# Storing the strand running sums to the prefix table step by step in `sum_strands`, with the store semaphores recounted

A Trainium2 kernel in raw Bass, reviewed for correctness before it was run.

## The reference

~~~python
import numpy as np
import jax
import jax.numpy as jnp
def _softmax(x, axis=-1):
    return jax.nn.softmax(x, axis=axis)
def _gelu(x):
    return jax.nn.gelu(x, approximate=True)
def _silu(x):
    return jax.nn.silu(x)
def _sigmoid(x):
    return jax.nn.sigmoid(x)
def _layernorm(x, axis=-1, eps=1e-05):
    m = jnp.mean(x, axis=axis, keepdims=True)
    v = jnp.var(x, axis=axis, keepdims=True)
    return (x - m) / jnp.sqrt(v + eps)
def _scatter_add(tgt, idx, src, axis=0):
    return tgt.at[idx].add(src)
def _segment_sum(src, seg, n):
    return jax.ops.segment_sum(src, seg, n)
kernel_name = 'mk_gnn_resnorm_d4_gnn_r8_66ef4c'
def setup_inputs(seed: int=0):
    np.random.seed(seed)
    _w = jnp.asarray
    def _rec_inputs():
        import jax
        import jax.numpy as jnp
        _gk = jax.random.key(seed)
        x = -8.776e-05 + 1 * jax.random.normal(jax.random.fold_in(_gk, 1), (6250, 128), jnp.float32)
        src = jax.random.randint(jax.random.fold_in(_gk, 2), (100000,), 0, 6250, jnp.int32)
        dst = jax.random.randint(jax.random.fold_in(_gk, 3), (100000,), 0, 6250, jnp.int32)
        _o = jnp.argsort(dst, stable=True)
        src = src[_o]
        dst = dst[_o]
        edge_type_32 = jax.random.randint(jax.random.fold_in(_gk, 13), (100000,), 0, 32, jnp.int32)
        edge_weight = jax.random.uniform(jax.random.fold_in(_gk, 14), (100000,), jnp.float32, 0.0, 0.999998)
        return (x, src, dst, edge_type_32, edge_weight)
    x, src, dst, edge_type_32, edge_weight = _rec_inputs()
    def _L0_gnn_setup():
        import jax, jax.numpy as jnp
        import numpy as np
        N = 5000
        E = 80000
        IN = 128
        H = 4
        C = 32
        key = jax.random.key(seed)
        ks = jax.random.split(key, 5)
        x = jax.random.normal(ks[0], (N, IN), dtype=jnp.float32)
        edge_index = jax.random.randint(ks[1], (2, E), 0, N, dtype=jnp.int64)
        W_lin = jax.random.normal(ks[2], (IN, H * C), dtype=jnp.float32) * 0.05
        b_lin = jnp.zeros((H * C,), dtype=jnp.float32)
        W_att = jax.random.normal(ks[3], (2 * H * C, H), dtype=jnp.float32) * 0.05
        b_att = jnp.zeros((H,), dtype=jnp.float32)
        return {'x': x, 'edge_index': edge_index, 'W_lin': W_lin, 'b_lin': b_lin, 'W_att': W_att, 'b_att': b_att}
    _L0_gnn_all = _L0_gnn_setup()
    _L0_gnn_in = {k: v for k, v in _L0_gnn_all.items() if k in ('W_lin', 'b_lin', 'W_att', 'b_att')}
    del _L0_gnn_all
    def _L1_gnn_setup():
        import jax, jax.numpy as jnp
        import numpy as np
        EPS = 0.0
        key = jax.random.key(seed)
        kx, ke, kw, k1, k2 = jax.random.split(key, 5)
        N, E, D, H = (12500, 75000, 128, 128)
        x = jax.random.normal(kx, (N, D), dtype=jnp.float32)
        edge_index = jax.random.randint(ke, (2, E), 0, N, dtype=jnp.int64)
        edge_weight = jax.random.uniform(kw, (E,), dtype=jnp.float32)
        W1 = jax.random.normal(k1, (D, H), dtype=jnp.float32) * (1.0 / np.sqrt(D))
        b1 = jnp.zeros((H,), dtype=jnp.float32)
        W2 = jax.random.normal(k2, (H, D), dtype=jnp.float32) * (1.0 / np.sqrt(H))
        b2 = jnp.zeros((D,), dtype=jnp.float32)
        return {'x': x, 'edge_index': edge_index, 'edge_weight': edge_weight, 'W1': W1, 'b1': b1, 'W2': W2, 'b2': b2}
    _L1_gnn_all = _L1_gnn_setup()
    _L1_gnn_in = {k: v for k, v in _L1_gnn_all.items() if k in ('W1', 'b1', 'W2', 'b2')}
    del _L1_gnn_all
    def _L2_gnn_setup():
        import jax, jax.numpy as jnp
        import numpy as np
        N = 3750
        E = 120000
        DIN = 128
        DOUT = 128
        R = 32
        NUM_RULES = 100
        ACTIVE = 4
        EPS = 1e-05
        key = jax.random.key(seed)
        ks = jax.random.split(key, 10)
        x = jax.random.normal(ks[0], (N, DIN), jnp.float32)
        src = jax.random.randint(ks[1], (E,), 0, N)
        dst = jax.random.randint(ks[2], (E,), 0, N)
        edge_type = jax.random.randint(ks[3], (E,), 0, R)
        rule_ids = jax.random.randint(ks[4], (ACTIVE,), 0, NUM_RULES)
        W_r = jax.random.normal(ks[5], (R, DIN, DOUT), jnp.float32) * 0.05
        Wq_w = jax.random.normal(ks[6], (DIN, DOUT), jnp.float32) * 0.05
        Wq_b = jnp.zeros((DOUT,), jnp.float32)
        Wk_w = jax.random.normal(ks[7], (3 * DIN, DOUT), jnp.float32) * 0.05
        Wk_b = jnp.zeros((DOUT,), jnp.float32)
        rule_emb = jax.random.normal(ks[8], (NUM_RULES, DIN), jnp.float32) * 0.05
        bias = jnp.zeros((DOUT,), jnp.float32)
        ln_gamma = jnp.ones((DOUT,), jnp.float32)
        ln_beta = jnp.zeros((DOUT,), jnp.float32)
        return {'x': x, 'W_r': W_r, 'Wq_w': Wq_w, 'Wq_b': Wq_b, 'Wk_w': Wk_w, 'Wk_b': Wk_b, 'rule_emb': rule_emb, 'bias': bias, 'ln_gamma': ln_gamma, 'ln_beta': ln_beta, 'src': src, 'dst': dst, 'edge_type': edge_type, 'rule_ids': rule_ids}
    _L2_gnn_all = _L2_gnn_setup()
    _L2_gnn_in = {k: v for k, v in _L2_gnn_all.items() if k in ('W_r', 'Wq_w', 'Wq_b', 'Wk_w', 'Wk_b', 'rule_emb', 'bias', 'ln_gamma', 'ln_beta', 'rule_ids')}
    del _L2_gnn_all
    def _L3_gnn_setup():
        import jax, jax.numpy as jnp
        import numpy as np
        N = 12500
        E = 200000
        D_IN = 128
        D_OUT = 128
        NEG_SLOPE = 0.2
        ALPHA = 0.2
        key = jax.random.key(seed)
        k1, k2, k3, k4, k5 = jax.random.split(key, 5)
        x = jax.random.normal(k1, (N, D_IN), dtype=jnp.float32)
        edge_index = jax.random.randint(k2, (2, E), 0, N, dtype=jnp.int64)
        W = jax.random.normal(k3, (D_IN, D_OUT), dtype=jnp.float32) / np.sqrt(D_IN)
        a_src = jax.random.normal(k4, (D_OUT,), dtype=jnp.float32) / np.sqrt(D_OUT)
        a_dst = jax.random.normal(k5, (D_OUT,), dtype=jnp.float32) / np.sqrt(D_OUT)
        bias = jnp.zeros((D_OUT,), dtype=jnp.float32)
        return {'x': x, 'edge_index': edge_index, 'W': W, 'a_src': a_src, 'a_dst': a_dst, 'bias': bias}
    _L3_gnn_all = _L3_gnn_setup()
    _L3_gnn_in = {k: v for k, v in _L3_gnn_all.items() if k in ('W', 'a_src', 'a_dst', 'bias')}
    del _L3_gnn_all
    return {'x': x, 'src': src, 'dst': dst, 'edge_type_32': edge_type_32, 'edge_weight': edge_weight, 'L0_gnn_W_lin': _L0_gnn_in['W_lin'], 'L0_gnn_b_lin': _L0_gnn_in['b_lin'], 'L0_gnn_W_att': _L0_gnn_in['W_att'], 'L0_gnn_b_att': _L0_gnn_in['b_att'], 'L1_gnn_W1': _L1_gnn_in['W1'], 'L1_gnn_b1': _L1_gnn_in['b1'], 'L1_gnn_W2': _L1_gnn_in['W2'], 'L1_gnn_b2': _L1_gnn_in['b2'], 'L2_gnn_W_r': _L2_gnn_in['W_r'], 'L2_gnn_Wq_w': _L2_gnn_in['Wq_w'], 'L2_gnn_Wq_b': _L2_gnn_in['Wq_b'], 'L2_gnn_Wk_w': _L2_gnn_in['Wk_w'], 'L2_gnn_Wk_b': _L2_gnn_in['Wk_b'], 'L2_gnn_rule_emb': _L2_gnn_in['rule_emb'], 'L2_gnn_bias': _L2_gnn_in['bias'], 'L2_gnn_ln_gamma': _L2_gnn_in['ln_gamma'], 'L2_gnn_ln_beta': _L2_gnn_in['ln_beta'], 'L2_gnn_rule_ids': _L2_gnn_in['rule_ids'], 'L3_gnn_W': _L3_gnn_in['W'], 'L3_gnn_a_src': _L3_gnn_in['a_src'], 'L3_gnn_a_dst': _L3_gnn_in['a_dst'], 'L3_gnn_bias': _L3_gnn_in['bias']}
def reference(x, src, dst, edge_type_32, edge_weight, L0_gnn_W_lin, L0_gnn_b_lin, L0_gnn_W_att, L0_gnn_b_att, L1_gnn_W1, L1_gnn_b1, L1_gnn_W2, L1_gnn_b2, L2_gnn_W_r, L2_gnn_Wq_w, L2_gnn_Wq_b, L2_gnn_Wk_w, L2_gnn_Wk_b, L2_gnn_rule_emb, L2_gnn_bias, L2_gnn_ln_gamma, L2_gnn_ln_beta, L2_gnn_rule_ids, L3_gnn_W, L3_gnn_a_src, L3_gnn_a_dst, L3_gnn_bias):
    import jax
    import jax.numpy as jnp
    def _L0_gnn_ref(x, edge_index, W_lin, b_lin, W_att, b_att):
        import jax, jax.numpy as jnp
        import numpy as np
        N = 5000
        E = 80000
        IN = 128
        H = 4
        C = 32
        n = x.shape[0]
        row, col = (edge_index[0], edge_index[1])
        xl = x @ W_lin + b_lin
        hc = xl.shape[1]
        s_i = xl @ W_att[:hc]
        s_j = xl @ W_att[hc:]
        alpha = s_i[row] + s_j[col] + b_att
        alpha = jnp.where(alpha >= 0, alpha, 0.2 * alpha)
        amax = jax.ops.segment_max(alpha, row, num_segments=n)
        alpha = jnp.exp(alpha - amax[row])
        asum = jax.ops.segment_sum(alpha, row, num_segments=n)
        alpha = alpha / (asum[row] + 1e-16)
        xh = xl.reshape(n, H, C)
        msg = alpha[:, :, None] * xh[row]
        out = jax.ops.segment_sum(msg, col, num_segments=n)
        deg = jax.ops.segment_sum(jnp.ones((row.shape[0],), xl.dtype), col, num_segments=n)
        out = jnp.where(deg[:, None, None] > 0, out, xh)
        return out.reshape(n, H * C)
    def _L1_gnn_ref(x, edge_index, edge_weight, W1, b1, W2, b2):
        import jax, jax.numpy as jnp
        import numpy as np
        EPS = 0.0
        N = x.shape[0]
        src, dst = (edge_index[0], edge_index[1])
        msg = edge_weight[:, None] * x[src]
        agg = jax.ops.segment_sum(msg, dst, num_segments=N)
        out = (1.0 + EPS) * x + agg
        h = jax.nn.relu(out @ W1 + b1)
        return h @ W2 + b2
    def _L2_gnn_ref(x, W_r, Wq_w, Wq_b, Wk_w, Wk_b, rule_emb, bias, ln_gamma, ln_beta, src, dst, edge_type, rule_ids):
        import jax, jax.numpy as jnp
        import numpy as np
        N = 3750
        E = 120000
        DIN = 128
        DOUT = 128
        R = 32
        NUM_RULES = 100
        ACTIVE = 4
        EPS = 1e-05
        n_nodes, _ = x.shape
        n_rel, _, dout = W_r.shape
        scale = 1.0 / jnp.sqrt(jnp.float32(dout))
        h_R = rule_emb[rule_ids]
        q = (x @ Wq_w + Wq_b)[dst]
        Wk1, Wk2, Wk3 = jnp.split(Wk_w, 3, axis=0)
        h_rel = W_r.mean(axis=-1)
        k_node = x @ Wk1
        k_rel = h_rel @ Wk2
        v_rule = h_R @ Wk3
        k_base = k_node[src] + k_rel[edge_type] + Wk_b
        score_base = jnp.sum(q * k_base, axis=-1)
        scores = (score_base[:, None] + q @ v_rule.T) * scale
        seg = edge_type * n_nodes + dst
        nseg = n_rel * n_nodes
        m = jax.ops.segment_max(scores, seg, num_segments=nseg)
        ex = jnp.exp(scores - m[seg])
        s = jax.ops.segment_sum(ex, seg, num_segments=nseg)
        attn = ex / s[seg]
        attn_mean = attn.mean(axis=-1)
        proj = jnp.einsum('nd,rdo->nro', x, W_r)
        msg = proj[src, edge_type] * attn_mean[:, None]
        out = jax.ops.segment_sum(msg, dst, num_segments=n_nodes) + bias
        mu = out.mean(axis=-1, keepdims=True)
        var = out.var(axis=-1, keepdims=True)
        out = (out - mu) * jax.lax.rsqrt(var + EPS) * ln_gamma + ln_beta
        return jax.nn.relu(out)
    def _L3_gnn_ref(x, edge_index, W, a_src, a_dst, bias):
        import jax, jax.numpy as jnp
        import numpy as np
        N = 12500
        E = 200000
        D_IN = 128
        D_OUT = 128
        NEG_SLOPE = 0.2
        ALPHA = 0.2
        n = x.shape[0]
        loops = jnp.arange(n, dtype=edge_index.dtype)
        src = jnp.concatenate([edge_index[0], loops])
        dst = jnp.concatenate([edge_index[1], loops])
        h = x @ W
        s_src = h @ a_src
        s_dst = h @ a_dst
        e = jax.nn.leaky_relu(s_src[src] + s_dst[dst], NEG_SLOPE)
        m = jax.ops.segment_max(e, dst, num_segments=n)
        ex = jnp.exp(e - m[dst])
        denom = jax.ops.segment_sum(ex, dst, num_segments=n)
        alpha = ex / denom[dst]
        out = jax.ops.segment_sum(h[src] * alpha[:, None], dst, num_segments=n) + bias
        return jax.nn.leaky_relu(out, ALPHA)
    edge_index = jnp.stack([src, dst])
    x = _layernorm(x + _L0_gnn_ref(x, edge_index, L0_gnn_W_lin, L0_gnn_b_lin, L0_gnn_W_att, L0_gnn_b_att), axis=-1)
    x = _layernorm(x + _L1_gnn_ref(x, edge_index, edge_weight, L1_gnn_W1, L1_gnn_b1, L1_gnn_W2, L1_gnn_b2), axis=-1)
    x = _layernorm(x + _L2_gnn_ref(x, L2_gnn_W_r, L2_gnn_Wq_w, L2_gnn_Wq_b, L2_gnn_Wk_w, L2_gnn_Wk_b, L2_gnn_rule_emb, L2_gnn_bias, L2_gnn_ln_gamma, L2_gnn_ln_beta, src, dst, edge_type_32, L2_gnn_rule_ids), axis=-1)
    x = _layernorm(x + _L3_gnn_ref(x, edge_index, L3_gnn_W, L3_gnn_a_src, L3_gnn_a_dst, L3_gnn_bias), axis=-1)
    return x
_drawn_inputs = setup_inputs
def setup_inputs(seed=0):
    import zlib
    import numpy as np
    out = dict(_drawn_inputs(seed))
    spreads = {'L0_gnn_b_lin': (0.0, 0.1),
     'L0_gnn_b_att': (0.0, 0.8),
     'L1_gnn_b1': (0.0, 0.1),
     'L1_gnn_b2': (0.0, 0.1),
     'L2_gnn_Wq_b': (0.0, 0.8),
     'L2_gnn_Wk_b': (0.0, 0.8),
     'L2_gnn_bias': (0.0, 0.1),
     'L2_gnn_ln_gamma': (1.0, 0.2),
     'L2_gnn_ln_beta': (0.0, 0.1),
     'L3_gnn_bias': (0.0, 0.1)}
    factors = {'L2_gnn_rule_emb': 8.0}
    for name, (base, spread) in spreads.items():
        noise = np.random.default_rng([zlib.crc32(name.encode()), seed]).standard_normal(out[name].shape)
        drawn = base * np.exp(spread * noise) if base else spread * noise
        out[name] = jnp.asarray(drawn.astype(out[name].dtype))
    for name, factor in factors.items():
        out[name] = (out[name] * factor).astype(out[name].dtype)
    return out
~~~

## The kernel before

This version passed the check below.

Parts that the change does not touch are left out, as marked.

~~~python
from contextlib import ExitStack
import concourse.bass as bass
from concourse import mybir
P = 128
D = 128
N_NODES = 6250
N_EDGES = 100000
HEADS = 4
TYPES = 32
RULES = 4
NB = 50
NP = P * NB
NREAL = N_NODES // NB
NC = 784
EP = P * NC
EFULL = N_EDGES // NC
EREST = N_EDGES - EFULL * NC
U = 8
STEPS = NC // (2 * U)
PAD_NODE = NP - 1
WIDE = 1024
ROWS = EP // WIDE
RFULL = N_EDGES // WIDE
RREST = N_EDGES - RFULL * WIDE
KEY0 = 864
ABOVE = 7000
HIGH, MID = 18, 13
TALLY = 16
MAGIC = 12582912.0
BIG = 1.0e38
ROW0 = D + 3 * HEADS
QROW = D + TYPES + RULES
ALU = mybir.AluOpType
ACT = mybir.ActivationFunctionType
# ... lines 35 to 37 left out
AX = mybir.AxisListType.X
class Space:
# ... lines 40 to 49 left out
    def sb(self, name, shape, dt=F32):
        return self.ctx.enter_context(self.nc.sbuf_tensor(f"{self.name}_{name}", shape, dt))
    def ps(self, name, shape, dt=F32):
        return self.ctx.enter_context(self.nc.psum_tensor(f"{self.name}_{name}", shape, dt))
    def sem(self, name):
        self.sems.append(self.nc.alloc_semaphore(f"{self.name}_{name}"))
# ... lines 56 to 124 left out
class Network:
    def __init__(self, nc, s, g, keys, pay=None):
# ... lines 127 to 134 left out
        self.steps = network_steps()
        self.stages = sum(k in ("flip", "straight") for k, _, _ in self.steps)
        self.turns = len(self.steps) - self.stages
        self.result = len(self.steps) % 2
# ... lines 139 to 279 left out
def sort_by_source(nc, g, a, wide, keys, rows, sjn, raw, counts, starts, orders, src_s, at_dst):
    W8 = D + 2 * HEADS
    groups = [list(range(b, min(b + 3, NB))) for b in range(0, NB, 3)]
    with Space(nc, "sa") as s:
# ... lines 284 to 309 left out
        with s.block() as block:
# ... lines 311 to 429 left out
            def _(sp):
# ... lines 431 to 471 left out
                sp.wait_ge(plain, 16 * 6)
                sp.wait_ge(filled, 16 * sum(-(-NC * n // (U * QROW)) for _, n in zs))
def sort_by_target(nc, g, a, wide, keys, pay, at_dst, sj, got, rows, orders, sent):
    with Space(nc, "sd") as s:
# ... lines 476 to 511 left out
                net.on_tensor(pe, lambda t: None)
            @block.scalar
            def _(act):
                net.on_scalar(act)
            @block.sync
            def _(sp):
                sp.wait_ge(ready, 1)
                sp.dma_start(g.prefix[EP:EP + 1, :], g.zero[0:1, 0:D]).then_inc(rowed, 16)
                sp.dma_start(g.prefix[EP + 1:, :].rearrange("(p c) f -> p (c f)", c=STRANDS), g.zero[:, 0:STRANDS * D]).then_inc(rowed, 16)
                sp.dma_start(g.prefix3[EP:EP + 1, :], nothing[:]).then_inc(rowed, 16)
                sp.dma_start(g.prefix3[EP + 1:, :], g.zero[:, 0:W3]).then_inc(rowed, 16)
                sp.dma_start(g.stats[EP:EP + 1, :], g.zero[0:1, 0:8]).then_inc(rowed, 16)
                sp.dma_start(g.stats[EP + 1:, :], g.zero[:, 0:8]).then_inc(rowed, 16)
                flat = g.spread_q[0:EP, :].rearrange("(p j) w -> p (j w)", j=NC)
                for i in range(NC // U):
                    sp.dma_start(flat[:, i * U * QROW:(i + 1) * U * QROW], g.zero[:]).then_inc(filled, 16)
                sp.wait_ge(net.ranked, 2 * net.stages)
                sp.dma_start(g.sorted_d.rearrange("(p j) -> p j", j=WIDE), keys[net.result][0:ROWS, :].bitcast(I32)).then_inc(kept, 16)
                sp.wait_ge(net.paid, 2 * net.stages)
                sp.dma_start(g.sorted_w.rearrange("(p j) -> p j", j=WIDE), pay[net.result][0:ROWS, :]).then_inc(kept, 16)
                sp.wait_ge(kept, 16 * 2)
                sp.dma_start(back[:], g.sorted_d.rearrange("(p j) -> p j", j=NC)).then_inc(fetched, 16)
                sp.dma_start(g.weight[:], g.sorted_w.rearrange("(p j) -> p j", j=NC)).then_inc(fetched, 16)
                sp.wait_ge(filled, 16 * (NC // U))
                sp.wait_ge(rowed, 16 * 6)
                sp.wait_ge(fetched, 16 * 2)
class Order:
    def __init__(self, s, name, by_strand=False):
        self.keep = s.sb(name + "keep", [P, NC])
        self.full = s.sb(name + "full", [P, P])
        self.some = s.sb(name + "some", [P, NB])
        self.lead_i = s.sb(name + "leadi", [P, 1], I32)
        if by_strand:
            self.strand_i = s.sb(name + "strandi", [P, STRANDS], I32)
            self.strand_full = s.sb(name + "strandfull", [P, STRANDS * P])
        self.end_i = s.sb(name + "endi", [P, NB], I32)
        self.start_i = s.sb(name + "starti", [P, NB], I32)
WIDTH, RING, ACCS = 16, 6, 2
BATCHES = [(lo, lo + WIDTH) for lo in range(0, NC - WIDTH, WIDTH)] + [(NC - WIDTH, NC - WIDTH // 2), (NC - WIDTH // 2, NC)]
class Aside:
    def indices(self, v, chain, g, idx):
        return v.tensor_copy(idx[:], g.src[:, 0:NC])
    def psum(self, s):
        pass
    def on_vector(self, eng, chain, k):
        pass
    def on_scalar(self, act, k):
        pass
    def on_pool(self, pool, k):
        pass
    def on_tensor(self, pe):
        pass
def sum_messages(nc, name, g, order, table, prefix, width, weigh, aside):
    with Space(nc, name) as s:
        rows = s.sb("rows", [P, RING, WIDTH, width])
        msg = s.sb("msg", [P, WIDTH, D])
        wide = weigh.wide
        acc = s.sb("acc", [P, ACCS, WIDTH, wide])
        idx = s.sb("idx", [P, NC], I32)
        aside.psum(s)
        ys, us, es, weighed, summed = s.sem("ys"), s.sem("us"), s.sem("es"), s.sem("weighed"), s.sem("summed")
        indexed = s.sem("indexed")
        got = [s.sem(f"got{r}") for r in range(RING)]
        stored = [s.sem(f"sto{r}") for r in range(ACCS)]
        w = weigh(nc, s, us, es, weighed, order, rows, msg, acc)
        def landed(k):
            return 16 * sum(hi - lo for lo, hi in BATCHES[k % RING:k + 1:RING])
        def sum_before(k, u):
            if u:
                return acc[:, k % ACCS, u - 1]
            return acc[:, (k - 1) % ACCS, BATCHES[k - 1][1] - BATCHES[k - 1][0] - 1] if k else acc[:, ACCS - 1, WIDTH - 1]
        with s.block() as block:
            @block.vector
            def _(eng):
                v = nc.vector
                chain = Chain(eng, ys)
                aside.indices(v, chain, g, idx).then_inc(indexed, 1)
                chain(v.memset(acc[:, ACCS - 1], 0.0))
                w.start(chain)
                for k, (lo, hi) in enumerate(BATCHES):
                    c = k % ACCS
                    aside.on_vector(eng, chain, k)
                    eng.wait_ge(got[k % RING], landed(k))
                    if k >= ACCS:
                        eng.wait_ge(stored[c], (k // ACCS) * 16)
                    if lo:
                        eng.wait_ge(summed, lo)
                    w.weigh(eng, chain, k, lo, hi, sum_before(k, 0))
                    for u in range(hi - lo):
                        if lo + u:
                            eng.wait_ge(summed, lo + u)
                        v.scalar_tensor_tensor(acc[:, c, u, 0:D], sum_before(k, u)[:, 0:D], w.factor(k, lo, u), msg[:, u],
                                               ALU.mult, ALU.add).then_inc(summed, 1)
                eng.wait_ge(summed, NC)
                v.tensor_copy(g.tail[:, 0], sum_before(len(BATCHES), 0)[:, 0:D])
                w.end(sum_before(len(BATCHES), 0))
            @block.tensor
            def _(pe):
                aside.on_tensor(pe)
            @block.scalar
            def _(act):
                for k, (lo, hi) in enumerate(BATCHES):
                    aside.on_scalar(act, k)
                    w.on_scalar(act, k, hi - lo)
            @block.gpsimd
            def _(pool):
                pool.wait_ge(indexed, 1)
                for k, (lo, hi) in enumerate(BATCHES):
                    aside.on_pool(pool, k)
                    if k >= RING:
                        hold(pool, weighed, k - RING + 1)
                    for u in range(hi - lo):
                        nc.gpsimd.indirect_dma_start(out=rows[:, k % RING, u, :], out_offset=None, in_=table,
                                                     in_offset=bass.IndirectOffsetOnAxis(ap=idx[:, lo + u:lo + u + 1], axis=0)).then_inc(got[k % RING], 16)
            @block.sync
            def _(sp):
                out = prefix[0:EP].rearrange("(p j) f -> p (j f)", j=NC)
                for k, (lo, hi) in enumerate(BATCHES):
                    sp.wait_ge(summed, hi)
                    sp.dma_start(out[:, lo * wide:hi * wide], acc[:, k % ACCS, 0:hi - lo].rearrange("p u f -> p (u f)")).then_inc(stored[k % ACCS], 16)
                for r in range(ACCS):
                    sp.wait_ge(stored[r], 16 * len(range(r, len(BATCHES), ACCS)))
class Online3:
    wide = D + 2
    def __init__(self, sd, ends):
        self.sd, self.ends = sd, ends
    def end(self, last):
        self.v.tensor_copy(self.ends, last[:, D:D + 2])
    def __call__(self, nc, s, us, es, weighed, order, rows, msg, acc):
        self.nc, self.us, self.es, self.acc = nc, us, es, acc
        self.rows, self.msg, self.v, self.order, self.weighed = rows, msg, nc.vector, order, weighed
        self.gap = s.sb("gap", [P, NC])
        self.most = s.sb("most", [P, NC + 1])
        self.e, self.old = s.sb("e", [P, WIDTH]), s.sb("old", [P, WIDTH])
        self.d = s.sb("d", [P, 2, 2, WIDTH])
        self.x = s.sb("xx", [P, 2, 2, WIDTH])
        return self
    def start(self, chain):
        v = self.v
        chain.add(v.memset(self.most[:, 0:1], -BIG))
        chain(v.tensor_scalar(self.gap[:], self.order.keep[:], BIG, -BIG, ALU.mult, ALU.add))
    def factor(self, k, lo, u):
        return self.x[:, k % 2, 0, u:u + 1]
    def weigh(self, eng, chain, k, lo, hi, before):
        n, h = hi - lo, k % 2
        v, e, old, d, x = self.v, self.e[:, 0:n], self.old[:, 0:n], self.d[:, h, :, 0:n], self.x[:, h, :, 0:n]
        rows, out, gap, most = self.rows[:, k % RING, 0:n], self.acc[:, k % ACCS, 0:n], self.gap[:, lo:hi], self.most[:, 1 + lo:1 + hi]
        chain(v.tensor_tensor(e, rows[:, :, D], self.sd[:, lo:hi], ALU.add))
        chain(v.scalar_tensor_tensor(e, e, 0.2, e, ALU.mult, ALU.max))
        chain(v.tensor_tensor_scan(most, gap, e, self.most[:, lo:lo + 1], ALU.add, ALU.max))
        chain.add(v.tensor_tensor(d[:, 1], e, most, ALU.subtract))
        chain(v.tensor_tensor(old, gap, self.most[:, lo:hi], ALU.add))
        v.tensor_tensor(d[:, 0], old, most, ALU.subtract).then_inc(self.us, 1)
        chain.add(v.tensor_copy(out[:, :, D], most))
        eng.wait_ge(self.es, k + 1)
        v.tensor_tensor(self.msg[:, 0:n], rows[:, :, 0:D], bc_last(x[:, 1], D), ALU.mult).then_inc(self.weighed, 1)
        chain.add(v.tensor_tensor_scan(out[:, :, D + 1], x[:, 0], x[:, 1], before[:, D + 1:D + 2], ALU.mult, ALU.add))
        eng.wait_ge(self.weighed, k + 1)
    def on_scalar(self, eng, k, n):
        eng.wait_ge(self.us, k + 1)
        self.nc.scalar.activation(self.x[:, k % 2, :, 0:n], self.d[:, k % 2, :, 0:n], ACT.Exp).then_inc(self.es, 1)
STRANDS = 4
STRIDE = NC // STRANDS
ABREAST = WIDTH // STRANDS
TURNS = [(lo, lo + ABREAST) for lo in range(0, STRIDE - ABREAST, ABREAST)] + [(STRIDE - ABREAST, STRIDE - ABREAST // 2), (STRIDE - ABREAST // 2, STRIDE)]
def strands(ap, lo, hi):
    return ap.rearrange("p (c j) -> p c j", c=STRANDS)[:, :, lo:hi]
def by_step(ap):
    return ap.rearrange("p (c j) -> p j c", c=STRANDS)
def by_strand(ap):
    return ap.rearrange("p (c u) f -> p c u f", c=STRANDS)
def sum_strands(nc, name, g, order, table, prefix, width, weigh, aside):
    with Space(nc, name) as s:
        rows = s.sb("rows", [P, RING, WIDTH, width])
        msg = s.sb("msg", [P, WIDTH, D])
        acc = s.sb("acc", [P, ACCS, WIDTH, D])
        keep, kept = s.ps("keep", [P, STRIDE, STRANDS]), s.ps("kept", [P, STRANDS, D])
        idx = s.sb("idx", [P, NC], I32)
        aside.psum(s)
        ys, us, es, weighed, summed = s.sem("ys"), s.sem("us"), s.sem("es"), s.sem("weighed"), s.sem("summed")
        indexed = s.sem("indexed")
        got = [s.sem(f"got{r}") for r in range(RING)]
        stored = [s.sem(f"sto{r}") for r in range(ACCS)]
        w = weigh(nc, s, us, es, weighed, rows, msg)
        def sums(k):
            lo, hi = TURNS[k]
            return by_strand(acc[:, k % ACCS, 0:STRANDS * (hi - lo)])
        with s.block() as block:
            @block.vector
            def _(eng):
                v = nc.vector
                chain = Chain(eng, ys)
                aside.indices(v, chain, g, idx).then_inc(indexed, 1)
                chain.add(v.memset(acc[:, ACCS - 1], 0.0))
                chain(v.tensor_copy(keep[:], by_step(order.keep[:])))
                last = by_strand(acc[:, ACCS - 1])[:, :, ABREAST - 1]
                for k, (lo, hi) in enumerate(TURNS):
                    aside.on_vector(eng, chain, k)
                    eng.wait_ge(got[k % RING], 16 * STRANDS * sum(b - a for a, b in TURNS[k % RING:k + 1:RING]))
                    if k >= ACCS:
                        eng.wait_ge(stored[k % ACCS], (k // ACCS) * 16)
                    if lo:
                        eng.wait_ge(summed, lo)
                    w.weigh(eng, chain, k, lo, hi)
                    for u in range(hi - lo):
                        if lo + u:
                            eng.wait_ge(summed, lo + u)
                        here = sums(k)[:, :, u]
                        chain(v.tensor_tensor(kept[:], last, bc_last(keep[:, lo + u], D), ALU.mult))
                        v.tensor_tensor(here, kept[:], by_strand(msg[:, 0:STRANDS * (hi - lo)])[:, :, u], ALU.add).then_inc(summed, 1)
                        last = here
                eng.wait_ge(summed, STRIDE)
                v.tensor_copy(g.tail[:], last)
            @block.tensor
            def _(pe):
                aside.on_tensor(pe)
            @block.scalar
            def _(act):
                for k, (lo, hi) in enumerate(TURNS):
                    aside.on_scalar(act, k)
                    w.on_scalar(act, k, STRANDS * (hi - lo))
            @block.gpsimd
            def _(pool):
                pool.wait_ge(indexed, 1)
                for k, (lo, hi) in enumerate(TURNS):
                    aside.on_pool(pool, k)
                    if k >= RING:
                        hold(pool, weighed, k - RING + 1)
                    for u in range(hi - lo):
                        for c in range(STRANDS):
                            j = c * STRIDE + lo + u
                            nc.gpsimd.indirect_dma_start(out=rows[:, k % RING, c * (hi - lo) + u, :], out_offset=None, in_=table,
                                                         in_offset=bass.IndirectOffsetOnAxis(ap=idx[:, j:j + 1], axis=0)).then_inc(got[k % RING], 16)
            @block.sync
            def _(sp):
                out = prefix[0:EP].rearrange("(p c j) f -> p c (j f)", c=STRANDS, j=STRIDE)
                for k, (lo, hi) in enumerate(TURNS):
                    sp.wait_ge(summed, hi)
                    sp.dma_start(out[:, :, lo * D:hi * D], sums(k).rearrange("p c u f -> p c (u f)")).then_inc(stored[k % ACCS], 16)
                for r in range(ACCS):
                    sp.wait_ge(stored[r], 16 * len(range(r, len(TURNS), ACCS)))
class Weighed:
    def on_scalar(self, act, k, n):
        pass
    def __init__(self, weight):
        self.weight = weight
    def __call__(self, nc, s, us, es, weighed, rows, msg):
        self.rows, self.msg, self.v, self.weighed = rows, msg, nc.vector, weighed
        self.factors = s.ps("factors", [P, STRIDE, STRANDS])
        return self
    def weigh(self, eng, chain, k, lo, hi):
        n = STRANDS * (hi - lo)
        if k == 0:
            chain(self.v.tensor_copy(self.factors[:], by_step(self.weight)))
        rows, msg = by_strand(self.rows[:, k % RING, 0:n, 0:D]), by_strand(self.msg[:, 0:n])
        factor, half = self.factors[:, lo:hi].rearrange("p j c -> p c j"), STRANDS // 2
        chain.add(self.v.tensor_tensor(msg[:, 0:half], rows[:, 0:half], bc_last3(factor[:, 0:half], D), ALU.mult))
        self.v.tensor_tensor(msg[:, half:], rows[:, half:], bc_last3(factor[:, half:], D), ALU.mult).then_inc(self.weighed, 1)
        chain.until()
        eng.wait_ge(self.weighed, k + 1)
class Attended0(Weighed):
    def __init__(self, sj):
        self.sj = sj
    def __call__(self, nc, s, us, es, weighed, rows, msg):
        self.nc, self.us, self.es = nc, us, es
        self.a = s.sb("a", [P, 2, WIDTH, HEADS])
        self.b = s.sb("b", [P, 2, WIDTH, HEADS])
        self.share = s.ps("share", [P, 2, WIDTH, HEADS])
        self.rows, self.msg, self.v, self.weighed = rows, msg, nc.vector, weighed
        return self
    def weigh(self, eng, chain, k, lo, hi):
        n = STRANDS * (hi - lo)
        v, a, b, rows, half = self.v, self.a[:, k % 2, 0:n], self.b[:, k % 2, 0:n], self.rows[:, k % RING, 0:n], n // 2
        sj = self.sj.rearrange("p w (c j) -> p c j w", c=STRANDS)[:, :, lo:hi]
        chain(v.tensor_tensor(by_strand(a), by_strand(rows[:, :, D:D + 4]), sj, ALU.add))
        chain(v.scalar_tensor_tensor(b, a, 0.2, a, ALU.mult, ALU.max))
        v.tensor_tensor(a, b, rows[:, :, D + 4:D + 8], ALU.subtract).then_inc(self.us, 1)
        eng.wait_ge(self.es, k + 1)
        share = self.share[:, k % 2, 0:n]
        chain(v.tensor_tensor(share, b, rows[:, :, D + 8:D + 12], ALU.mult))
        def weigh(c):
            return v.tensor_tensor(self.msg[:, c].rearrange("p u (w f) -> p (u w) f", w=HEADS),
                                   rows[:, c, 0:D].rearrange("p u (w f) -> p u w f", w=HEADS), bc_last3(share[:, c], D // HEADS), ALU.mult)
        chain.add(weigh(slice(0, half)))
        weigh(slice(half, n)).then_inc(self.weighed, 1)
        chain.until()
        eng.wait_ge(self.weighed, k + 1)
    def on_scalar(self, eng, k, n):
        eng.wait_ge(self.us, k + 1)
        self.nc.scalar.activation(self.b[:, k % 2, 0:n], self.a[:, k % 2, 0:n], ACT.Exp).then_inc(self.es, 1)
class StrandEnds:
    def __init__(self, nc, s, g, order):
        self.nc, self.g, self.order = nc, g, order
        self.run, self.lead, self.own = s.sb("srun", [P, NC]), s.sb("slead", [P, STRANDS]), s.sb("sown", [P, STRANDS])
        self.full, self.ps = s.sb("sfull", [P, STRANDS]), s.ps("sps", [P, P, STRANDS])
        self.gone, self.spread = s.sem("sgone"), s.sem("sspread")
    def on_vector(self, eng, chain):
        v, g, keep, run, lead, own = self.nc.vector, self.g, self.order.keep[:], self.run, self.lead, self.own
        v.tensor_reduce(self.full[:], strands(keep, 0, STRIDE), AX, ALU.min).then_inc(self.gone, 1)
        for c in range(STRANDS):
            lo, hi = c * STRIDE, (c + 1) * STRIDE
            chain.add(v.memset(run[:, lo:lo + 1], float(lo)))
            chain.add(v.tensor_tensor_scan(run[:, lo + 1:hi], keep[:, lo + 1:hi], keep[:, lo + 1:hi], 1.0, ALU.mult, ALU.min))
            chain.add(v.tensor_scalar(own[:, c:c + 1], g.part[:], float(STRANDS), float(EP + 1 + c), ALU.mult, ALU.add))
        chain.until()
        chain(v.tensor_reduce(lead[:], strands(run[:], 0, STRIDE), AX, ALU.add))
        chain(v.scalar_tensor_tensor(lead[:], g.part[:].to_broadcast([P, STRANDS]), float(NC), lead[:], ALU.mult, ALU.add))
        chain(v.tensor_tensor(lead[:], lead[:], own[:], ALU.subtract))
        chain(v.tensor_tensor(lead[:], lead[:], strands(keep, 0, 1)[:, :, 0], ALU.mult))
        chain(v.tensor_tensor(lead[:], lead[:], own[:], ALU.add))
        chain(v.tensor_copy(self.order.strand_i[:], lead[:]))
        eng.wait_ge(self.spread, 1)
        chain(v.tensor_copy(self.order.strand_full[:], self.ps[:].rearrange("p q c -> p (q c)")))
    def on_tensor(self, pe):
        pe.wait_ge(self.gone, 1)
        for c in range(STRANDS):
            mm = self.nc.tensor.matmul(self.ps[:, :, c], self.full[:, c:c + 1].to_broadcast([P, P]), self.g.ident[:], start=True, stop=True)
        mm.then_inc(self.spread, 1)
def load_weights(nc, name, pairs):
    with Space(nc, name) as s:
        ld = s.sem("ld")
        with s.block() as block:
            @block.sync
            def _(sp):
                for dst, src in pairs:
                    sp.dma_start(dst, src).then_inc(ld, 16)
                sp.wait_ge(ld, 16 * len(pairs))
def row_bc(a):
    return a.rearrange("(o n) -> o n", o=1).broadcast_to([P, a.shape[0]])
def xcol(t, b):
    return t[:, bass.ds(b, 1), :].rearrange("p o f -> p (o f)")
def store_rows(nc, name, pairs):
    load_weights(nc, name, pairs)
def by_nodes(table):
    return table.rearrange("(p b) w -> p b w", b=NB)
GROUP = 4
GROUPS = [list(range(b, min(b + GROUP, NB))) for b in range(0, NB, GROUP)]
ROOTS = [4, 9, len(GROUPS) - 1]
WALL = QROW + D
W3 = D + 2
def span(group):
    return slice(group[0], group[-1] + 1)
class Completion:
    def __init__(self, nc, s, g, order, prefix, width, ps):
        self.nc, self.g, self.order, self.prefix = nc, g, order, prefix
        self.ps, self.row, self.shifted = ps, s.sb("leadrow", [P, width]), s.sb("shifted", [P, P])
        self.turned, self.moved, self.back = s.sem("cturned"), s.sem("cmoved"), s.sem("cback")
        self.lead, self.fixed, self.sent, self.cleared = s.sem("clead"), s.sem("cfixed"), s.sem("csent"), s.sem("ccleared")
    def on_pool(self, pool):
        where = self.order.lead_i
        self.nc.gpsimd.indirect_dma_start(out=self.row[:], out_offset=None, in_=self.prefix,
                                          in_offset=bass.IndirectOffsetOnAxis(ap=where[:, 0:1], axis=0)).then_inc(self.lead, 16)
        pool.wait_ge(self.fixed, 1)
        self.nc.gpsimd.indirect_dma_start(out=self.prefix, out_offset=bass.IndirectOffsetOnAxis(ap=where[:, 0:1], axis=0),
                                          in_=self.row[:], in_offset=None).then_inc(self.sent, 16)
        pool.wait_ge(self.sent, 16)
    def on_tensor(self, pe):
        self.nc.tensor.transpose(self.ps[:, 0], self.g.tail[:, 0], self.g.ident[:]).then_inc(self.turned, 1)
        pe.wait_ge(self.moved, 1)
        self.nc.tensor.transpose(self.ps[:, 1], self.shifted[:], self.g.ident[:]).then_inc(self.back, 1)
    def on_vector(self, eng):
        v = self.nc.vector
        v.memset(self.shifted[:, 0:1], 0.0).then_inc(self.cleared, 1)
        eng.wait_ge(self.cleared, 1)
        eng.wait_ge(self.turned, 1)
        v.tensor_tensor_scan(self.shifted[:, 1:P], self.order.full[:, 0:P - 1], self.ps[:, 0, 0:P - 1], 0.0, ALU.mult, ALU.add).then_inc(self.moved, 1)
        eng.wait_ge(self.lead, 16)
        eng.wait_ge(self.back, 1)
        v.scalar_tensor_tensor(self.row[:], self.ps[:, 1], self.order.keep[:, 0:1], self.row[:], ALU.mult, ALU.add).then_inc(self.fixed, 1)
class StrandCompletion:
    def __init__(self, nc, s, g, order, prefix, ps, back):
        self.nc, self.g, self.order, self.prefix = nc, g, order, prefix
        self.ps, self.back, self.row, self.shifted = ps, back, s.sb("leadrow", [P, STRANDS, D]), s.sb("shifted", [P, P, STRANDS])
        self.turned, self.moved, self.returned = s.sem("cturned"), s.sem("cmoved"), s.sem("cback")
        self.lead, self.fixed, self.sent, self.cleared = s.sem("clead"), s.sem("cfixed"), s.sem("csent"), s.sem("ccleared")
    def on_pool(self, pool):
        where = self.order.strand_i
        for c in range(STRANDS):
            self.nc.gpsimd.indirect_dma_start(out=self.row[:, c, :], out_offset=None, in_=self.prefix,
                                              in_offset=bass.IndirectOffsetOnAxis(ap=where[:, c:c + 1], axis=0)).then_inc(self.lead, 16)
        for c in range(STRANDS):
            pool.wait_ge(self.fixed, c + 1)
            self.nc.gpsimd.indirect_dma_start(out=self.prefix, out_offset=bass.IndirectOffsetOnAxis(ap=where[:, c:c + 1], axis=0),
                                              in_=self.row[:, c, :], in_offset=None).then_inc(self.sent, 16)
        pool.wait_ge(self.sent, 16 * STRANDS)
    def on_tensor(self, pe):
        t = self.nc.tensor
        ps = self.ps.rearrange("p u q -> p (u q)").rearrange("p (q c) -> p q c", c=STRANDS)
        for c in range(STRANDS):
            mm = t.transpose(ps[:, :, c], self.g.tail[:, c], self.g.ident[:])
        mm.then_inc(self.turned, 1)
        pe.wait_ge(self.moved, 1)
        for c in range(STRANDS):
            mm = t.transpose(self.back[:, c], self.shifted[:, :, c], self.g.ident[:])
        mm.then_inc(self.returned, 1)
    def on_vector(self, eng):
        v, n = self.nc.vector, P * STRANDS
        shifted, ps = self.shifted[:].rearrange("p q c -> p (q c)"), self.ps.rearrange("p u q -> p (u q)")
        v.memset(shifted[:, 0:1], 0.0).then_inc(self.cleared, 1)
        eng.wait_ge(self.cleared, 1)
        eng.wait_ge(self.turned, 1)
        v.tensor_tensor_scan(shifted[:, 1:n], self.order.strand_full[:, 0:n - 1], ps[:, 0:n - 1], 0.0, ALU.mult, ALU.add).then_inc(self.moved, 1)
        eng.wait_ge(self.lead, 16 * STRANDS)
        eng.wait_ge(self.returned, 1)
        for c in range(STRANDS):
            v.scalar_tensor_tensor(self.row[:, c], self.back[:, c], self.order.keep[:, c * STRIDE:c * STRIDE + 1], self.row[:, c],
                                   ALU.mult, ALU.add).then_inc(self.fixed, 1)
class Norm:
    def __init__(self, nc, s, g, name):
        self.nc, self.g = nc, g
        self.m, self.r = s.sb(name + "m", [P, NB]), s.sb(name + "r", [P, NB])
        self.sq = s.sb(name + "sq", [P, GROUP, D])
        self.asked, self.squared, self.rooted = s.sem(name + "asked"), s.sem(name + "squared"), s.sem(name + "rooted")
    def center(self, chain, k, y):
        v, m = self.nc.vector, self.m[:, span(GROUPS[k])]
        chain(v.tensor_reduce(m, y, AX, ALU.add))
        v.tensor_scalar(m, m, -1.0 / D, None, ALU.mult).then_inc(self.asked, 1)
    def square(self, act, k, y):
        if k:
            act.wait_ge(self.squared, GROUPS[k - 1][-1] + 1)
        act.wait_ge(self.asked, k + 1)
        for u, b in enumerate(GROUPS[k]):
            self.nc.scalar.activation(self.sq[:, u], y[:, u], ACT.Square, bias=self.m[:, b:b + 1],
                                      accum_out=self.r[:, b:b + 1]).then_inc(self.squared, 1)
    def root(self, act, k, last):
        act.wait_ge(self.squared, GROUPS[last][-1] + 1)
        r = self.r[:, GROUPS[k][0]:GROUPS[last][-1] + 1]
        self.nc.scalar.activation(r, r, ACT.Sqrt, bias=self.g.eps[:], scale=1.0 / D).then_inc(self.rooted, 1)
    def on_scalar(self, act, k, y):
        self.square(act, k, y)
        self.root(act, k, k)
    def apply(self, eng, chain, k, out, y, done, root=None):
        v, r = self.nc.vector, self.r[:, span(GROUPS[k])]
        eng.wait_ge(self.rooted, k + 1 if root is None else root)
        chain(v.reciprocal(r, r))
        for u, b in enumerate(GROUPS[k]):
            v.tensor_scalar(out[:, u], y[:, u], self.m[:, b:b + 1], self.r[:, b:b + 1], ALU.add, ALU.mult).then_inc(done, 1)
def fetch_groups(nc, prefix, order, agg, got):
    for k, group in enumerate(GROUPS):
        for b in group:
            nc.gpsimd.indirect_dma_start(out=agg[:, b, :], out_offset=None, in_=prefix,
# ... lines 953 to 1565 left out
FETCHED = [0, 320, 640, 728, 768, NC]
BESIDE = FETCHED[2]
# ... lines 1568 to 2028 left out
def kernel_body(nc, a, out, layers=4):
    with Space(nc, "g") as s:
        g, O = Shared(), Shared()
        def dram(name, shape, dt=F32):
            return nc.dram_tensor(name, shape, dt, kind="Internal").ap()
# ... lines 2034 to 2070 left out
_INS = ['x', 'src', 'dst', 'edge_type_32', 'edge_weight', 'L0_gnn_W_lin', 'L0_gnn_b_lin', 'L0_gnn_W_att', 'L0_gnn_b_att',
# ... lines 2072 to 2074 left out
LAYERS = 4
def kernel(**inputs):
# ... lines 2077 to 2082 left out
    for name in _INS:
        arr = _np.ascontiguousarray(inputs[name])
        arrays[f"in_{name}_dram"] = arr
        args[name] = nc.dram_tensor(f"in_{name}_dram", arr.shape, _mybir.dt.from_np(arr.dtype), kind="ExternalInput").ap()
    out = nc.dram_tensor("out_0_dram", (N_NODES, D), F32, kind="ExternalOutput").ap()
# ... lines 2088 to 2091 left out
~~~

## The change

`sum_strands` keeps four running sums per partition and writes every partial sum to the `prefix` table in DRAM. Previously the sync engine waited for a whole turn of up to four steps and stored it in one transfer. Now it stores each step's four rows as soon as that step's sum is counted in `summed`, so stores start earlier and less remains after the last step. The waits on `stored`, by the vector engine before it reuses an accumulator slot and by the sync engine at the end, count steps instead of turns.

~~~diff
--- before.py
+++ after.py
@@ -708,9 +708,9 @@
                 for k, (lo, hi) in enumerate(TURNS):
                     aside.on_vector(eng, chain, k)
                     eng.wait_ge(got[k % RING], 16 * STRANDS * sum(b - a for a, b in TURNS[k % RING:k + 1:RING]))
                     if k >= ACCS:
-                        eng.wait_ge(stored[k % ACCS], (k // ACCS) * 16)
+                        eng.wait_ge(stored[k % ACCS], 16 * sum(b - a for a, b in TURNS[k % ACCS:k:ACCS]))
                     if lo:
                         eng.wait_ge(summed, lo)
                     w.weigh(eng, chain, k, lo, hi)
                     for u in range(hi - lo):
@@ -745,12 +745,13 @@
             @block.sync
             def _(sp):
                 out = prefix[0:EP].rearrange("(p c j) f -> p c (j f)", c=STRANDS, j=STRIDE)
                 for k, (lo, hi) in enumerate(TURNS):
-                    sp.wait_ge(summed, hi)
-                    sp.dma_start(out[:, :, lo * D:hi * D], sums(k).rearrange("p c u f -> p c (u f)")).then_inc(stored[k % ACCS], 16)
+                    for u in range(hi - lo):
+                        sp.wait_ge(summed, lo + u + 1)
+                        sp.dma_start(out[:, :, (lo + u) * D:(lo + u + 1) * D], sums(k)[:, :, u]).then_inc(stored[k % ACCS], 16)
                 for r in range(ACCS):
-                    sp.wait_ge(stored[r], 16 * len(range(r, len(TURNS), ACCS)))
+                    sp.wait_ge(stored[r], 16 * sum(b - a for a, b in TURNS[r::ACCS]))
 class Weighed:
     def on_scalar(self, act, k, n):
         pass
     def __init__(self, weight):
~~~

## The check

The check is the build for the chip, then a run in the instruction-level simulator with its race detector on. The run must end, and the outputs must be finite and agree with the reference within bounds. The ways it can end:

A. it passes
B. a data race: two accesses to the same memory (SBUF, PSUM or DRAM) that nothing orders, a PSUM bank conflict among them
C. a semaphore race: a wait that different increments can meet, or an increment or clear that is not ordered with a wait and can change what the wait sees
D. deadlock or hang: instructions wait on each other for ever, whether the build finds the cycle, the simulator stops, or the run times out
E. NaN or inf turns up in an output or on the way
F. wrong values: finite, but they differ from the reference by more than the check allows
G. a read of memory that was never written or still holds another tile's data, or an access out of bounds
H. the build refuses the kernel: no space, an operand or instruction that the hardware rules do not allow, or a check of the builder such as low-precision accumulation
I. the chip stops the program with an error

## The review, before the run

**Constants.** `STRIDE` is 784/4 = 196 and `ABREAST` is 4. `TURNS` holds 48 turns of four steps plus (192,194) and (194,196), which makes 50 turns and 196 steps. `ACCS` is 2.

**Reuse of an `acc` slot (highest risk).** The vector engine writes slot k % 2 and the store DMAs read it. Each turn now adds 16·(hi−lo) to `stored[k % ACCS]`.
- The vector waits for `16 * sum(b - a for a, b in TURNS[k % ACCS:k:ACCS])`. At k=2 that is turn 0 alone: 64, four DMAs.
- At k=3 it is turn 1: 64. At k=48 it covers turns 0,2,…,46: 24·4·16 = 1536. At k=49 it covers turns 1,…,47: also 1536.
- The slice excludes k itself, so the wait needs no store that has yet to be issued.

**Several DMAs in flight on one semaphore.** The DMA page of the Trainium skill warns that increments of a later DMA can fill the count for an earlier one. Here the threshold equals every increment issued on that semaphore so far. Turn k's own stores need `summed >= lo + u + 1`, which the vector produces only after this wait. No partial set of completions can satisfy it. `got` already works this way.

**Store against production.** The sync engine waits `sp.wait_ge(summed, lo + u + 1)`. Step lo+u is the (lo+u+1)-th increment, carried by the `tensor_tensor` that writes `here`. The vector also waits for each count before the next step, so the increments are serial.

**Reading a slot while it is still being filled (new).** The DMA for step u reads `sums(k)[:, :, u]`, while the vector may write `sums(k)[:, :, u + 1]`.
- In a full turn the entries are c·4+u: {0,4,8,12} for u=0 and {1,5,9,13} for u=1. In a short turn they are {0,2,4,6} and {1,3,5,7}. The bytes are disjoint 512-byte runs.
- The vector's later use of column u as `last` is only a read.
- This place deserves the least trust: the spans interleave, so a detector working on bounding ranges would object. The earlier version already kept interleaved DRAM writes of consecutive turns in flight, which suggests that strides are resolved, though it does not prove it for SBUF.

**Initial slot.** `memset(acc[:, ACCS - 1], 0.0)` feeds `last` at step 0. Turn 1 overwrites slot 1 later on the same engine, behind `summed` waits. No store reads the memset contents.

**DRAM destination.** `out[:, :, (lo + u) * D:(lo + u + 1) * D]` is [128, 4, 128], matching the source. It addresses row p·784 + c·196 + lo+u, the row the turn-wide store gave that element. Every row is written once, so concurrent stores do not overlap.

**Final drain.** `TURNS[r::ACCS]` gives 24·4+2 = 98 steps for each r, so both waits are for 1568. Total issued is 196·16 = 3136 = 2·1568. Later readers and the clearing of semaphores remain behind all stores. A count of 1568 is already used elsewhere: `filled` reaches 16·98.

**Deadlock.** The vector in turn k needs stores from turn k−2. Those need only `summed` values through that turn's `hi`, already produced. The sync queue issues them in step order, with nothing ahead that depends on turn k. There is no cycle.

**Build and DMA rules.** The source takes partitions from dim 0 and has a contiguous last dimension of 512 bytes. It is the access pattern the vector already uses for `here`. Each store has 512 runs over 16 engines, far from the descriptor limit. The generator variables `a, b` are local to their expressions.

**PSUM and numerics.** `keep`, `kept`, `factors` and `share` are untouched. The same values reach the same rows, so no rounding changes. `sum_messages` keeps its own one-store-per-batch count and is unaffected.

Chances: A 0.88, B 0.05, C 0.03, D 0.01, E 0.005, F 0.01, G 0.005, H 0.01, I 0.00.

Forecast: A.

## The result

The version passed the check. It also gave the right result on a Trainium2 chip.

## An earlier try

An earlier version of this change failed with a semaphore race:

~~~text
SemaphoreRace: SP (I-13154) waits for semaphore $115 l0z_got2 >= 64, which can be met by Pool (I-10807) (incremented it to 16), Pool (I-10810) (incremented it to 32), Pool (I-10813) (incremented it to 48), Pool (I-10816) (incremented it to 64) and also by Pool (I-10843) (incremented it to 208), Pool (I-10846) (incremented it to 224), Pool (I-10849) (incremented it to 240), Pool (I-10852) (incremented it to 256): on hardware the wait may pass after either.
~~~

From that version to this one:

~~~diff
--- before.py
+++ after.py
@@ -555,19 +555,18 @@
         pass
     def on_vector(self, eng, chain, k):
         pass
     def on_scalar(self, act, k):
         pass
     def on_pool(self, pool, k):
         pass
     def on_tensor(self, pe):
         pass
-PARTS = 4
 def sum_messages(nc, name, g, order, table, prefix, width, weigh, aside):
     with Space(nc, name) as s:
         rows = s.sb("rows", [P, RING, WIDTH, width])
         msg = s.sb("msg", [P, WIDTH, D])
         wide = weigh.wide
         acc = s.sb("acc", [P, ACCS, WIDTH, wide])
         idx = s.sb("idx", [P, NC], I32)
         aside.psum(s)
         ys, us, es, weighed, summed = s.sem("ys"), s.sem("us"), s.sem("es"), s.sem("weighed"), s.sem("summed")
@@ -588,19 +587,19 @@
                 chain = Chain(eng, ys)
                 aside.indices(v, chain, g, idx).then_inc(indexed, 1)
                 chain(v.memset(acc[:, ACCS - 1], 0.0))
                 w.start(chain)
                 for k, (lo, hi) in enumerate(BATCHES):
                     c = k % ACCS
                     aside.on_vector(eng, chain, k)
                     eng.wait_ge(got[k % RING], landed(k))
                     if k >= ACCS:
-                        eng.wait_ge(stored[c], (k // ACCS) * 16 * PARTS)
+                        eng.wait_ge(stored[c], (k // ACCS) * 16)
                     if lo:
                         eng.wait_ge(summed, lo)
                     w.weigh(eng, chain, k, lo, hi, sum_before(k, 0))
                     for u in range(hi - lo):
                         if lo + u:
                             eng.wait_ge(summed, lo + u)
                         v.scalar_tensor_tensor(acc[:, c, u, 0:D], sum_before(k, u)[:, 0:D], w.factor(k, lo, u), msg[:, u],
                                                ALU.mult, ALU.add).then_inc(summed, 1)
                 eng.wait_ge(summed, NC)
@@ -622,27 +621,22 @@
                     if k >= RING:
                         hold(pool, weighed, k - RING + 1)
                     for u in range(hi - lo):
                         nc.gpsimd.indirect_dma_start(out=rows[:, k % RING, u, :], out_offset=None, in_=table,
                                                      in_offset=bass.IndirectOffsetOnAxis(ap=idx[:, lo + u:lo + u + 1], axis=0)).then_inc(got[k % RING], 16)
             @block.sync
             def _(sp):
                 out = prefix[0:EP].rearrange("(p j) f -> p (j f)", j=NC)
                 for k, (lo, hi) in enumerate(BATCHES):
-                    n = (hi - lo) // PARTS
-                    for q in range(PARTS):
-                        if q and k + 2 < len(BATCHES):
-                            sp.wait_ge(got[(k + 2) % RING], landed(k + 2) - 16 * (PARTS - q) * (BATCHES[k + 2][1] - BATCHES[k + 2][0]) // PARTS)
-                        sp.wait_ge(summed, lo + (q + 1) * n)
-                        sp.dma_start(out[:, (lo + q * n) * wide:(lo + (q + 1) * n) * wide],
-                                     acc[:, k % ACCS, q * n:(q + 1) * n].rearrange("p u f -> p (u f)")).then_inc(stored[k % ACCS], 16)
+                    sp.wait_ge(summed, hi)
+                    sp.dma_start(out[:, lo * wide:hi * wide], acc[:, k % ACCS, 0:hi - lo].rearrange("p u f -> p (u f)")).then_inc(stored[k % ACCS], 16)
                 for r in range(ACCS):
-                    sp.wait_ge(stored[r], 16 * PARTS * len(range(r, len(BATCHES), ACCS)))
+                    sp.wait_ge(stored[r], 16 * len(range(r, len(BATCHES), ACCS)))
 class Online3:
     wide = D + 2
     def __init__(self, sd, ends):
         self.sd, self.ends = sd, ends
     def end(self, last):
         self.v.tensor_copy(self.ends, last[:, D:D + 2])
     def __call__(self, nc, s, us, es, weighed, order, rows, msg, acc):
         self.nc, self.us, self.es, self.acc = nc, us, es, acc
         self.rows, self.msg, self.v, self.order, self.weighed = rows, msg, nc.vector, order, weighed
@@ -709,19 +703,19 @@
                 chain = Chain(eng, ys)
                 aside.indices(v, chain, g, idx).then_inc(indexed, 1)
                 chain.add(v.memset(acc[:, ACCS - 1], 0.0))
                 chain(v.tensor_copy(keep[:], by_step(order.keep[:])))
                 last = by_strand(acc[:, ACCS - 1])[:, :, ABREAST - 1]
                 for k, (lo, hi) in enumerate(TURNS):
                     aside.on_vector(eng, chain, k)
                     eng.wait_ge(got[k % RING], 16 * STRANDS * sum(b - a for a, b in TURNS[k % RING:k + 1:RING]))
                     if k >= ACCS:
-                        eng.wait_ge(stored[k % ACCS], (k // ACCS) * 16 * STRANDS)
+                        eng.wait_ge(stored[k % ACCS], 16 * sum(b - a for a, b in TURNS[k % ACCS:k:ACCS]))
                     if lo:
                         eng.wait_ge(summed, lo)
                     w.weigh(eng, chain, k, lo, hi)
                     for u in range(hi - lo):
                         if lo + u:
                             eng.wait_ge(summed, lo + u)
                         here = sums(k)[:, :, u]
                         chain(v.tensor_tensor(kept[:], last, bc_last(keep[:, lo + u], D), ALU.mult))
                         v.tensor_tensor(here, kept[:], by_strand(msg[:, 0:STRANDS * (hi - lo)])[:, :, u], ALU.add).then_inc(summed, 1)
@@ -746,26 +740,23 @@
                     for u in range(hi - lo):
                         for c in range(STRANDS):
                             j = c * STRIDE + lo + u
                             nc.gpsimd.indirect_dma_start(out=rows[:, k % RING, c * (hi - lo) + u, :], out_offset=None, in_=table,
                                                          in_offset=bass.IndirectOffsetOnAxis(ap=idx[:, j:j + 1], axis=0)).then_inc(got[k % RING], 16)
             @block.sync
             def _(sp):
                 out = prefix[0:EP].rearrange("(p c j) f -> p c (j f)", c=STRANDS, j=STRIDE)
                 for k, (lo, hi) in enumerate(TURNS):
-                    sp.wait_ge(summed, hi)
-                    for c in range(STRANDS):
-                        if c and k + 2 < len(TURNS):
-                            sp.wait_ge(got[(k + 2) % RING], 16 * (STRANDS * sum(b - a for a, b in TURNS[(k + 2) % RING:k + 2:RING])
-                                                                  + c * (TURNS[k + 2][1] - TURNS[k + 2][0])))
-                        sp.dma_start(out[:, c, lo * D:hi * D], sums(k)[:, c].rearrange("p u f -> p (u f)")).then_inc(stored[k % ACCS], 16)
+                    for u in range(hi - lo):
+                        sp.wait_ge(summed, lo + u + 1)
+                        sp.dma_start(out[:, :, (lo + u) * D:(lo + u + 1) * D], sums(k)[:, :, u]).then_inc(stored[k % ACCS], 16)
                 for r in range(ACCS):
-                    sp.wait_ge(stored[r], 16 * STRANDS * len(range(r, len(TURNS), ACCS)))
+                    sp.wait_ge(stored[r], 16 * sum(b - a for a, b in TURNS[r::ACCS]))
 class Weighed:
     def on_scalar(self, act, k, n):
         pass
     def __init__(self, weight):
         self.weight = weight
     def __call__(self, nc, s, us, es, weighed, rows, msg):
         self.rows, self.msg, self.v, self.weighed = rows, msg, nc.vector, weighed
         self.factors = s.ps("factors", [P, STRIDE, STRANDS])
         return self
~~~

## Which parts matter

Each of these was run through the same check:

- the change without its part at lines 712 to 712 (from `eng.wait_ge(stored[k % ACCS], (k // ACCS) * 16)`) of the kernel before: failed with a semaphore race ("SemaphoreRace: DVE (I-9076) waits for semaphore $119 l0z_sto0 >= 16, which can be met by SP (I-13152) (incremented it to 16) and also by SP (I-13158) (incremented it to 64): on hardware the wait may pass after either.")
- the change without its part at lines 749 to 752 (from `sp.wait_ge(summed, hi)`) of the kernel before: deadlocked ("DeadlockException: Deadlock detected! / simulate(): machine quiescent with 17 timeline(s) still parked — deadlock: /   core 0 I-10611: parked on SemWait { wait: SyncWait { sync_type: semaphore, id: 108, ant_name: Some("l0z_us"), wait_mode: sem_ge_imm, wait_value: Some(3), wait_reg: None }, receive_overhead_ns: 8 }")

## Why

**Slot reuse against the store counts.** This is the place that runs with a part left out decide.
- A store DMA reads `acc` slot k % 2, and the vector engine writes that slot again two turns later. The order comes from `eng.wait_ge(stored[k % ACCS], 16 * sum(b - a for a, b in TURNS[k % ACCS:k:ACCS]))`.
- At k=2 the sum covers turn 0, which issues four stores on `stored[0]`, so the wait is for 64. The sync engine issues turn 2's first store only after `summed >= 9`, and the vector engine produces that count after this wait. So 64 is every increment that can exist then, and it can be reached only when all four stores have landed.
- With the old wait kept, k=2 asks for 16 while four stores share the semaphore. That run failed: `l0z_sto0 >= 16` can be met by the increment to 16 and also by the one to 64. Those are the first and fourth stores of turn 0.

**The opposite mismatch.** Putting lines 749 to 752 back restores one store per turn, and the old final wait, under the new vector wait.
- In vector order, turn 2's wait on `stored[0]` stands before `w.weigh`, which raises `us`. Turn 0's single store gives 16, and the wait is for 64.
- On the scalar engine, `Attended0.on_scalar` waits for `us` to reach k + 1 before its activation. Turns 0 and 1 have raised it to 2.
- On the sync engine, the stores of turns 0 and 1 come first, then the wait for `summed >= 12`, which turn 2 has to produce.
- So the vector engine waits for increments that nobody issues, and the other two wait for the vector engine. The run deadlocked with a waiter parked on `l0z_us` at value 3, which agrees. The message prints only that waiter; the other two places follow from the counts.

**When a store may start.** `sp.wait_ge(summed, lo + u + 1)` follows a semaphore that one engine raises by one per step, on the instruction that writes `here`. The vector engine itself waits for each count before the next step, so each value has one meaning.
- The earlier try paced its stores with waits on `got[(k + 2) % RING]`. In `sum_strands` at k=0 and c=1 that wait is 64, while turn 2 alone adds 16 gathers of 16, or 256, on `got[2]`.
- The message shows the first four gathers and a later four as alternative ways to reach 64. A partial count over DMAs in flight names no particular DMA. This version has no such wait.

**Short turns.** The last two turns have two steps, one in each slot. The final wait sums steps: 24·4 + 2 = 98 per slot, or 1568, and 2·1568 = 196·16. The earlier try's `16 * STRANDS * len(...)` suited four stores in every turn. Here it would ask for 1600, which never comes (not run). The old `16 * len(...)` asks for 400, so the block could end with stores still in flight (not run alone).

**A slot stored while it is filled.** The store of step u reads entries c·4+u. The vector engine writes c·4+u+1 meanwhile and only reads column u as `last`. In a short turn the stride is 2. The bytes are disjoint, and the detector passed the interleaved spans.

**Not settled.** No timing is shown, so nothing tells whether the earlier stores save time. The final wait was not tested apart from the store loop.

## On a chip

The result states that this version also gave the right result on a Trainium2 chip, so correctness there rests on that run and not on the simulator alone. A run with the right result does not by itself prove the ordering; for that the argument is the code, where the `stored` waits ask for the full count issued so far and no later store on that semaphore can be issued before they pass, and the Trainium skill's page "DMA: Bandwidth & Descriptors", which says that an intermediate value does not tell which bytes have landed. Speed on the chip is not shown.

## The review in hindsight

The forecast was right. The deciding step was: "Here the threshold equals every increment issued on that semaphore so far", backed by the argument that turn k's own stores cannot be issued before the vector engine passes its wait. The run with the old wait kept failed for want of exactly that property.

The deadlock section also held: of the runs shown, only the one with the old store loop under the new vector wait deadlocked. Counting the short turns, 24·4+2 = 98 steps per slot, closed the final drain.

The place named as deserving least trust, the interleaved SBUF reads and writes inside one slot, did not trip the detector. The runs with a part left out failed instead on the agreement between the number of stores and the waits, which the review had put first as "highest risk". There is no real flaw in the steps; the doubt about bounding ranges could not be closed from the code printed.

## What to carry to other kernels

When one DMA per trip is split into several, recount every wait on its completion semaphore, on the engine that reuses the buffer as well as in the final drain, and count short last trips separately. A wait left too low became a semaphore race here, and a wait raised without the matching DMAs became a deadlock. Set each DMA wait to the full count issued on that semaphore by that point, check that no later DMA on it can be issued before that count has landed, and do not pace work on a part of a group of DMAs in flight on one semaphore. To follow progress step by step, wait on a semaphore that one engine raises serially, as `summed` is here.
